# A change to a kernel

A Trainium2 kernel in raw Bass for eight cores. Each change is traced through the code before it is run; then its result is given, and at the end why.

## The inputs

The reference program's inputs, by name, type and shape, before any split over the cores:

~~~text
L0_attn_a_x: float32 [16, 1024, 256]
L0_attn_a_Wq: float32 [256, 128]
L0_attn_a_bq: float32 [128]
L0_attn_a_Wk: float32 [256, 128]
L0_attn_a_bk: float32 [128]
L0_attn_a_Wv: float32 [256, 128]
L0_attn_a_bv: float32 [128]
L0_attn_a_Wg: float32 [256, 128]
L0_attn_a_bg: float32 [128]
L0_attn_a_Wo: float32 [128, 256]
L0_attn_a_bo: float32 [256]
L0_attn_a_gamma: float32 [256]
L0_attn_a_beta: float32 [256]
L0_attn_b_conv_w: float32 [256, 1, 4]
L0_attn_b_conv_b: float32 [256]
L0_attn_b_Win: float32 [256, 80]
L0_attn_b_b_in: float32 [80]
L0_attn_b_Wout: float32 [16, 256]
L0_attn_b_b_out: float32 [256]
L0_attn_b_A_log: float32 [16]
L0_ffn_w_gate: float32 [704, 256]
L0_ffn_w_up: float32 [704, 256]
L0_ffn_w_down: float32 [256, 704]
~~~

## The kernel

This version passes the check below. Parts that the changes do not touch are left out, as marked.

~~~python
from contextlib import ExitStack
import concourse.bass as bass
from concourse import mybir
F32 = mybir.dt.float32
F16 = mybir.dt.float16
BF16 = mybir.dt.bfloat16
I32 = mybir.dt.int32
ALU = mybir.AluOpType
ACT = mybir.ActivationFunctionType
AX_X = mybir.AxisListType.X
P = 128
CORES = 8
QUADRANT = 32
LN_EPS = 1e-5
QBLOCK = 16
# ... lines 16 to 29 left out
class WeightQuantizer:
    GATE, UP, DOWN = range(3)
    def __init__(self, nc, ctx, ident, ident16, w_gate, w_up, w_down, gateT, upT, downT, downT_low, units, floors,
                 peak_bank, turn_banks):
        def sb(name, shape, dtype=F32):
            return ctx.enter_context(nc.sbuf_tensor(f"w_{name}", shape, dtype))
        def sem(name):
            return ctx.enter_context(nc.semaphore(f"w_{name}"))
        self.nc, self.ident, self.ident16 = nc, ident, ident16
        self.w_gate, self.w_up, self.w_down = w_gate, w_up, w_down
        self.gateT, self.upT, self.downT, self.downT_low = gateT, upT, downT, downT_low
        self.units, self.floors = units, floors
# ... lines 42 to 73 left out
    def load_gate(self, sp):
        half, full = P // 2, self.full
# ... lines 76 to 78 left out
        sp.dma_start(gate[0:half, full], self.w_gate[body:self.inter]).then_inc(self.loaded[0], 16)
        sp.dma_start(gate[half:P, full], self.w_up[0:half]).then_inc(self.loaded[0], 16)
# ... lines 81 to 86 left out
    def scales_on_vector(self, dve, j):
        nc = self.nc
        scale, inverse, done = self.blocks(self.scale, j), self.blocks(self.inverse, j), self.SCALE_STEPS * j
        if j == 0:
            nc.vector.tensor_copy(self.ident16[:], self.ident[:]).then_inc(self.peaked, 1)
# ... lines 92 to 100 left out
    def peaks_on_vector(self, dve):
        nc, half = self.nc, P // 2
# ... lines 103 to 112 left out
    def peaks_on_tensor(self, pe):
        pe.wait_ge(self.peaked, self.PEAKED)
        self.nc.tensor.transpose(self.peaks_ps, self.peaks[:], self.ident[:]).then_inc(self.peaks_turned, 1)
# ... lines 116 to 127 left out
    def lifts_on_vector(self, dve):
        nc, unit, inv_unit, units, products, ready = self.nc, self.unit, self.inv_unit, self.units, self.products, self.lift_ready
# ... lines 130 to 132 left out
        nc.vector.memset(self.floors[:, IB:IB + XB], X_LIFT * SCALE_FLOOR).then_inc(ready, 1)
        nc.vector.memset(units[:, 3:4], -0.5).then_inc(ready, 1)
        nc.vector.memset(units[:, 4:5], LN_EPS * X_LIFT ** -2).then_inc(ready, 1)
# ... lines 136 to 138 left out
        nc.vector.tensor_scalar(units[:, 0:1], unit[:, 0:1], 1.0 / (X_LIFT * W_LIFT), None, ALU.mult).then_inc(ready, 1)
        dve.wait_ge(ready, 7)
        nc.vector.tensor_scalar(units[:, 1:2], inv_unit[:, 0:1], -H_LIFT / (X_LIFT * W_LIFT), None, ALU.mult).then_inc(ready, 1)
# ... lines 142 to 190 left out
    def turn_rounds(self):
# ... lines 192 to 194 left out
        for first, count in chunks_of(len(row_tiles), 4):
            for c in range(self.hidden // P):
                turns = [(self.rows(j)[:, m * self.hidden + c * P:m * self.hidden + (c + 1) * P], slice(i * P, (i + 1) * P))
                         for i, (j, m) in enumerate(row_tiles[first:first + count])]
                leaves = []
                for weight, dest, lo, hi in ((self.GATE, self.gateT, 0, edge), (self.UP, self.upT, edge, 2 * edge)):
                    begin, end = max(lo, first * P), min(hi, (first + count) * P)
                    if begin < end:
                        parts = [dest[:, o, c, begin - lo:end - lo] for o in range(2)]
                        leaves.append((weight, slice(begin - first * P, end - first * P), *parts))
                rounds.append((turns, max(j for j, _ in row_tiles[first:first + count]) + 1, leaves))
        D = self.hidden
        for first, count in chunks_of(self.downT.shape[1], 2):
            turns = []
            for c in range(first, first + count):
                at = (c - first) * D
                for i in range(D // P):
                    cols = slice(at + i * P, at + (i + 1) * P)
                    turns.append((self.down[:, i, c * P:(c + 1) * P], cols))
            rounds.append((turns, 3, [(self.DOWN, slice(0, count * D), self.downT[:, first:first + count],
                                       self.downT_low[:, first:first + count])]))
        return rounds
    def highs_through(self, r):
        return sum(len(leaves) for _, _, leaves in self.rounds[:r + 1])
    def lows_through(self, r):
        return self.highs_through(r)
    def bank(self, r):
        return self.turn_banks[:, r % self.turn_banks.shape[1]]
    def shaped(self, ap, like):
        return ap if len(like.shape) == 2 else ap.rearrange("p (a b) -> p a b", b=like.shape[2])
    def turn_on_tensor(self, pe, r):
        turns, jobs, _ = self.rounds[r]
        pe.wait_ge(self.quantized, jobs)
        before = r - self.turn_banks.shape[1]
        if before >= 0:
            pe.wait_ge(self.high_ready, self.highs_through(before))
            pe.wait_ge(self.low_ready, self.lows_through(before))
        for source, cols in turns:
            last = self.nc.tensor.transpose(self.bank(r)[:, cols], source, self.ident[:])
        last.then_inc(self.turned, 1)
    def high_on_scalar(self, act, r):
        act.wait_ge(self.turned, r + 1)
        act.wait_ge(self.lift_ready, self.LIFTED)
        for weight, cols, high, _ in self.rounds[r][2]:
            self.nc.scalar.activation(high, self.shaped(self.bank(r)[:, cols], high), ACT.Identity,
                                      scale=self.lift[:, weight:weight + 1]).then_inc(self.high_ready, 1)
    def low_on_vector(self, dve, r):
        leaves = self.rounds[r][2]
        dve.wait_ge(self.high_ready, self.highs_through(r))
# ... lines 244 to 250 stand in the diff
    G = T * P
    groups = batches * seq // G
    per_batch = seq // G
    DC = D // P
    BASE = 32
    SMALL = 6
# ... lines 257 to 260 left out
    def sb(name, shape):
        return ctx.enter_context(nc.sbuf_tensor(name, shape, F32))
    def sem(name):
        return ctx.enter_context(nc.semaphore(name))
    w_qkg = sb("w_qkg", [P, 3, DC, S])
    w_v = sb("w_v", [P, DC, S])
    w_o = sb("w_o", [P, D])
    b_qkg = sb("b_qkg", [P, 3])
    bv_all = sb("bv_all", [P, S])
    bo_all = sb("bo_all", [P, D])
    gamma_all = sb("gamma_all", [P, D])
    beta_all = sb("beta_all", [P, D])
# ... lines 273 to 280 left out
    norm = sb("norm", [P, T, D])
    residual = sb("residual", [P, 2, T, D])
# ... lines 283 to 287 left out
    masked = sb("masked", [P, SMALL, T, BASE])
    diagonal = sb("diagonal", [P, T, BASE])
    scoresT = sb("scoresT", [P, T, P])
    keys = sb("keys", [P, T, S])
    state = sb("state", [P, 2 * T, S])
    outT = keys[:].rearrange("p t s -> p (t s)")
    y = sb("y", [P, T, D])
    small_ps = banks[:, 0:2].rearrange("p b c -> p (b c)")
    off_ps = banks[:, 2].rearrange("p (t c) -> p t c", t=T)
# ... lines 297 to 302 stand in the diff
    x_loaded = [sem(f"x_loaded{i}") for i in range(2)]
    constants = sem("a_constants")
    bn_ready, x_stats, x_rstd_ready, norm_ready = sem("bn_ready"), sem("x_stats"), sem("x_rstd_ready"), sem("norm_ready")
# ... lines 306 to 311 left out
    masked_ready, diagonal_ready = sem("masked_ready"), sem("diagonal_ready")
    off_ready, scores_ready = sem("off_ready"), sem("scores_ready")
    keys_done, keys_ready, update_done, state_ready = sem("keys_done"), sem("keys_ready"), sem("update_done"), sem("state_ready")
    out_done, outT_ready, y_done, y_ready = sem("out_done"), sem("outT_ready"), sem("y_done"), sem("y_ready")
# ... lines 316 to 318 left out
    x_view = x_in.rearrange("b (h t p) d -> (b h) p t d", t=T, p=P)
# ... lines 320 to 325 left out
    quantizer = quantizer_of(ctx, update_ps, proj_ps)
    PLACES = 4
    ALL = (0, 1, 2)
    turn_places = [(groups, place) for place in range(PLACES)]
# ... lines 330 to 332 left out
    MIDDLE = 4
    def rounds_at(k, place):
        if (k, place) not in turn_places:
# ... lines 336 to 341 stand in the diff
        return x_res[:, bass.ds(n * T + t, 1), :].rearrange("p o d -> p (o d)")
    def sync(sp):
        def load(n, i):
            sp.dma_start(x_res[:, bass.ds(n * T, T), :], x_view[bass.ds(n, 1)].rearrange("o p t d -> p (o t) d")
                         ).then_inc(x_loaded[i], 16)
        load(0, 0)
        load_ident(sp, ident_in)
        for i, w in enumerate((Wq, Wk, Wg)):
            sp.dma_start(w_qkg[:, i], w.rearrange("(c p) s -> p c s", p=P)).then_inc(weights_in, 16)
        sp.dma_start(w_v[:], Wv.rearrange("(c p) s -> p c s", p=P)).then_inc(weights_in, 16)
        for i, b in enumerate((bq, bk, bg)):
            sp.dma_start(b_qkg[:, i:i + 1], b.rearrange("(p o) -> p o", o=1)).then_inc(biases_in, 16)
        sp.dma_start(bv_all[:], bv.partition_broadcast(P)).then_inc(biases_in, 16)
        sp.dma_start(bo_all[:], bo.partition_broadcast(P)).then_inc(bo_in, 16)
        load(1, 1)
        quantizer.load_gate(sp)
        load_masks(sp, masks_in)
        sp.dma_start(beta_all[:], beta.partition_broadcast(P)).then_inc(beta_in, 16)
        quantizer.load_others(sp)
        sp.dma_start(w_o[:], Wo).then_inc(output_in, 16)
        sp.dma_start(gamma_all[:], gamma.partition_broadcast(P)).then_inc(output_in, 16)
        for pair in range(1, groups // 2):
            for i in range(2):
                sp.wait_ge(x_loaded[i], pair * 16)
# ... lines 366 to 371 stand in the diff
        nc.gpsimd.memset(scoresT[:], 0.0).then_inc(constants, 1)
        pool.wait_ge(constants, 4)
        def add_bo(n, p):
# ... lines 375 to 377 left out
            if n >= 2:
                pool.wait_ge(y_ready, n - 1)
            nc.gpsimd.tensor_tensor(residual[:, p], norm[:], broadcast(bo_all[:].unsqueeze(1), [P, T, D]),
                                    ALU.add).then_inc(bo_ready, 1)
        def add_beta(n):
# ... lines 383 to 385 left out
            xn = x_res[:, bass.ds(n * T, T), :]
            nc.gpsimd.tensor_tensor(xn, xn, broadcast(beta_all[:].unsqueeze(1), [P, T, D]),
                                    ALU.add).then_inc(beta_ready, 1)
        def step(k, p, parts=ALL):
            if k == 0:
                add_bo(k, p)
            if live(k - 1, groups):
# ... lines 393 to 397 left out
            if 1 in parts and live(k - 2, groups):
# ... lines 399 to 408 left out
            if live(k + 1, groups):
# ... lines 410 to 420 left out
            if live(k - 1, groups):
                pool.wait_ge(decay_ready, STEPS * k)
            if k >= 1 and live(k, groups):
# ... lines 424 to 426 left out
            if 2 in parts and live(k - 2, groups):
# ... lines 428 to 430 left out
                nc.gpsimd.tensor_tensor(y[:], y[:], broadcast(gamma_all[:].unsqueeze(1), [P, T, D]),
                                        ALU.mult).then_inc(scaled_ready, 1)
            if k == groups:
                add_beta(groups - 1)
# ... lines 435 to 440 stand in the diff
                    pe.wait_ge(k_ready, n + 1)
                    if n >= 1:
                        pe.wait_ge(masked_ready, n)
            else:
                pe.wait_ge(decay_ready, STEPS * n + HALVES * (i - 1) + half + 1)
            if i == SMALL and half == 0 and n >= 1:
                pe.wait_ge(off_ready, n)
            qn, kn = qk[:, p, 0], qk[:, p, 1]
            for c in range(half * T // HALVES, (half + 1) * T // HALVES):
                if i < SMALL:
                    for b in range(P // BASE):
                        t0 = c * P + b * BASE
                        last = nc.tensor.matmul(
                            small_ps[b * BASE:(b + 1) * BASE, (i * T + c) * BASE:(i * T + c + 1) * BASE],
                            kn[:, t0:t0 + BASE], qn[:, t0:t0 + BASE], start=True, stop=True)
# ... lines 456 to 461 left out
                                                qn[:, c * P + t0:c * P + t0 + m], start=True, stop=True)
            last.then_inc(level_done, 1)
        def y_product(n):
# ... lines 465 to 472 stand in the diff
            last.then_inc(y_done, 1)
        def transposes(n, p, c):
            if c == 0:
# ... lines 476 to 478 left out
            for t in range(T):
                last = nc.tensor.transpose(proj_ps[:, c, t * P:(t + 1) * P],
                                           norm[:, t, c * P:(c + 1) * P], ident[:])
# ... lines 482 to 494 left out
        def turn(k, place):
            for i in rounds_at(k, place):
                if i == 0:
                    pe.wait_ge(k_ready, groups)
                    pe.wait_ge(g_ready, groups)
                    pe.wait_ge(v_ready, groups)
                quantizer.turn_on_tensor(pe, i)
        def step(k, p, parts=ALL):
# ... lines 503 to 508 stand in the diff
                level(n, r, 0, 1)
                level(n, r, 1, 0)
                level(n, r, 1, 1)
            if k == 2:
                quantizer.powers_on_tensor(pe)
            if 0 in parts and live(k - 2, groups):
                y_product(k - 2)
            for i in range(2, 8):
                if a and i in (3, 4):
                    transposes(k, p, i - 3)
                for half in range(HALVES):
                    if b:
                        level(n, r, i, half)
                    if a and i == 5:
                        project(2, 1, half, g_done)
                    if a and i == 6:
                        if half == 0:
                            pe.wait_ge(q_ready, k + 1)
                        v_product((2 * half, 2 * half + 1), k, half == 1)
# ... lines 528 to 534 left out
                            pe.wait_ge(normT_ready, DC * k + c + 1)
                            project(0, 2, c, q_done)
                        for c in range(DC):
                            project(1, 0, c, k_done)
# ... lines 539 to 544 stand in the diff
                for c in range(T):
# ... lines 546 to 557 stand in the diff
                    out = out_ps[:, c * P:(c + 1) * P]
                    last = nc.tensor.matmul(out, v[:, r, c], scoresT[:, c], start=True, stop=first)
                    if not first:
                        pe.wait_ge(state_ready, T * n + c)
# ... lines 562 to 564 left out
            if k == 1:
                pe.wait_ge(state_ready, T)
                quantizer.peaks_on_tensor(pe)
        return step
    def scalar(act):
# ... lines 570 to 574 left out
        def step(k, p, parts=ALL):
            if 0 in parts and live(k - 2, groups):
# ... lines 577 to 580 left out
            if live(k, groups):
# ... lines 582 to 607 left out
            if 2 in parts and live(k - 2, groups):
# ... lines 609 to 635 left out
    def vector(dve):
        def decay(n, p, i, half):
            cols = G // HALVES
            here = slice(half * cols, (half + 1) * cols)
            if i == 0:
                dve.wait_ge(level_done, LEVELS * n + half + 1)
# ... lines 642 to 652 left out
            dve.wait_ge(level_done, LEVELS * n + HALVES * i + half + 1)
            dve.wait_ge(decay_ready, STEPS * n + HALVES * (i - 1) + half + 1)
            if i == 7 and half == 0 and n >= 1:
                dve.wait_ge(state_ready, T * n)
# ... lines 657 to 660 left out
        def step(k, p, parts=ALL):
# ... lines 662 to 686 left out
            if c:
# ... lines 688 to 691 left out
                nc.vector.tensor_tensor(y[:], y_ps[:].rearrange("p b (t d) -> p (b t) d", d=D), residual[:, p],
                                        ALU.add).then_inc(y_ready, 1)
                dve.wait_ge(y_ready, k - 1)
# ... lines 695 to 734 left out
            if b:
                dve.wait_ge(level_done, LEVELS * n + HALVES * SMALL)
# ... lines 737 to 740 left out
                nc.vector.tensor_tensor(
                    masked[:], small_ps[:, 0:SMALL * T * BASE].rearrange("p (l t e) -> p l t e", l=SMALL, t=T),
                    broadcast(level_masks[:].unsqueeze(2), [P, SMALL, T, BASE]), ALU.mult).then_inc(masked_ready, 1)
# ... lines 744 to 752 left out
            if live(k, groups):
# ... lines 754 to 758 left out
            if b:
                dve.wait_ge(update_done, n + 1)
                dve.wait_ge(decay_ready, STEPS * n + STEPS)
                for t in range(T):
                    update = update_ps[:, t * S:(t + 1) * S]
                    leaving = state[:, (r * T + t + 1) % (2 * T)]
                    if n >= 1 or t:
                        dve.wait_ge(state_ready, T * n + t)
# ... lines 767 to 771 left out
                    last.then_inc(state_ready, 1)
# ... lines 773 to 776 left out
    programs.ALL, programs.groups, programs.group_tiles, programs.quantizer = ALL, groups, T, quantizer
    programs.later_in, programs.later_loads = later_in, later_loads
    programs.x1_ready, programs.y_ready = x1_ready, y_ready
    programs.masked_ready, programs.off_ready = masked_ready, off_ready
    return programs
class StateSpaceWeights:
    KINDS = 3
    def __init__(self, nc, ctx, conv_w, Win, A_log, Wout):
        def sb(what, shape):
            return ctx.enter_context(nc.sbuf_tensor(f"s_{what}", shape, F32))
        D, self.taps = conv_w.shape[0], conv_w.shape[2]
        self.N = A_log.shape[0]
        self.DC = D // P
        self.E = (Win.shape[1] - self.N) // 2 // self.N
        self.rows = (self.KINDS - 1) * QUADRANT + self.N
        assert self.E == 2
        self.w_in, self.w_mean = sb("w_in", [P, self.DC, Win.shape[1]]), sb("w_mean", [P, self.DC, self.rows])
# ... lines 794 to 796 left out
        self.w_out = sb("w_out", [self.N + 1, D])
        self.loads = 6 + self.DC + self.E
    def load(self, sp, loaded, conv_w, conv_b, Win, b_in, Wout, b_out, A_log):
# ... lines 800 to 804 left out
        for i in range(E):
            sp.dma_start(self.b_pair[:, 0, i:i + 1], b_in[0:N].rearrange("(n o) -> n o", o=1)).then_inc(loaded, 16)
        sp.dma_start(self.b_pair[:, 1:], b_in[N:].rearrange("(k n e) -> n k e", n=N, e=E)).then_inc(loaded, 16)
# ... lines 808 to 814 stand in the diff
    half = inter // 2
    XB, HB = D // QBLOCK, inter // QBLOCK
    B = HB + XB
    W = inter + D
# ... lines 819 to 823 left out
    BANK = banks.shape[2]
# ... lines 825 to 829 left out
    N, TAPS, rows = ssm.N, ssm.taps, ssm.rows
    LEFT = (TAPS - 1) // 2
    RIGHT = TAPS - 1 - LEFT
    per_seq = seq // P
    sequences = tiles // per_seq
    HALF = seq // 2
    per_half = HALF // P
    FLAT = 1e-4
    DELTA, B_ROWS, C_ROWS = (slice(kind * QUADRANT, kind * QUADRANT + N) for kind in range(3))
# ... lines 839 to 847 left out
    def sb(what, shape, dtype=F32):
        return ctx.enter_context(nc.sbuf_tensor(f"f_{what}", shape, dtype))
    def sem(what):
        return ctx.enter_context(nc.semaphore(f"f_{what}"))
    row_sum, mean, squares = sb("row_sum", [P, 2]), sb("mean", [P, 2]), sb("squares", [P, 2])
    rstd, shift, unused = sb("rstd", [P, 2]), sb("shift", [P, 2]), sb("unused", [P, 2, D])
    root = sb("root", [P, 2])
    minus_half, eps = units[:, 3:4], units[:, 4:5]
    t_all, magic, total = sb("t", [P, 2, W]), sb("magic", [P, W]), sb("total", [P, W])
    on_grid = sb("on_grid", [P, W], F16)
    scale, inverse = sb("scale", [P, 2, B]), sb("inverse", [P, B])
    high, low = sb("high", [P, 2, B, 2], BF16), sb("low", [P, 2, B, 2], F16)
    parts = sb("parts", [P, 2, 2, W], F16)
    xT = sb("xT", [P, 2, 2 * DC, P], F16)
    hT_two = (sb("hT", [P, HC, P], F16),
              before.quantizer.magic[:, 0:HC * P // 2].bitcast(F16).rearrange("p (c t) -> p c t", t=P))
    silu = sb("silu", [P, 2, inter])
    both_ps = banks[:, 0:3].rearrange("p b c -> p (b c)")
    gate_ps, up_ps = both_ps[:, 0:inter], both_ps[:, 3 * BANK - inter:3 * BANK]
    hT_ps = banks[:, 7].bitcast(F16).rearrange("p (c t) -> p c t", t=P)
    y_ps = banks[:, 6, 0:D]
    xT_s_ps = banks[:, 5]
    xT_ps = xT_s_ps[:, 0:DC * P].bitcast(F16).rearrange("p (c t) -> p c t", t=P)
    s_T_ps = xT_s_ps[:, DC * P:2 * DC * P].rearrange("p (c t) -> p c t", t=P)
    s_bn, s_mv, s_rstd = sb("s_bn", [P, 6]), sb("s_mv", [P, 2, 2]), sb("s_rstd", [P, 2])
    s_shift = sb("s_shift", [P, 2])
    s_eps, s_minus_one = sb("s_eps", [P, 1]), sb("s_minus_one", [P, 1])
    s_norm = sb("s_norm", [P, 2, D])
    s_normT = sb("s_normT", [P, sequences, DC, LEFT + seq + RIGHT])
    s_conv = sb("s_conv", [P, 2, DC, HALF])
    soft, decay, taylor, b_bar = (before.quantizer.w[0:N, i * HALF:(i + 1) * HALF] for i in range(4))
    state = before.quantizer.w[0:N, 4 * HALF:6 * HALF].rearrange("n (h l) -> n h l", h=2)
    gated = sb("gated", [N + 1, HALF])
# ... lines 881 to 886 stand in the diff
        sem("shift_ready"), sem("norm_ready"))
    peaks, scale_ready, inverse_ready = sem("peaks"), sem("scale_ready"), sem("inverse_ready")
    high_ready, split_ready = sem("high_ready"), sem("split_ready")
# ... lines 890 to 901 left out
        sem("s_T_done"), sem("s_normT_ready"), sem("tap_ready"), sem("conv_step"))
    projected, evacuated, exp_ready, log_ready, soft_ready, decay_ready, taylor_ready = (
        sem("projected"), sem("evacuated"), sem("exp_ready"), sem("log_ready"), sem("soft_ready"),
# ... lines 905 to 910 stand in the diff
    FOLDS = (TAPS - 1) * DC
    SCAN_STEPS = 4
    def live(n):
# ... lines 914 to 920 left out
    def wait_some(eng, semaphore, count):
        if count > 0:
            eng.wait_ge(semaphore, count)
    def tile_of(n):
        return n if n < tiles else n - tiles - GAP
    def x_tile(i):
        return x_res[:, i, :]
# ... lines 928 to 944 left out
    def sync(sp):
        for j in range(tiles // STORE):
            sp.wait_ge(y_added, tiles + j * STORE + STORE)
            sp.dma_start(out_view[j], x_res[:, j * STORE:(j + 1) * STORE, :]).then_inc(stored, 16)
        sp.wait_ge(stored, 16 * (tiles // STORE))
    def gpsimd(pool):
# ... lines 951 to 953 left out
        nc.gpsimd.memset(s_normT[:, :, :, LEFT + seq:], 0.0).then_inc(s_cleared, 1)
        nc.gpsimd.memset(s_conv[:, 1, :, HALF - 1:], 0.0).then_inc(s_cleared, 1)
        nc.gpsimd.memset(gated[:], 1.0).then_inc(s_cleared, 1)
        nc.gpsimd.memset(ssm.w_mean[:], 0.0).then_inc(s_cleared, 1)
        pool.wait_ge(s_cleared, CLEARED)
        def feed_forward(k):
            p = k % 2
            if slot_live(k):
                blocks, t = slot_blocks(k), by_block(t_all[:, p, slot_cols(k)])
                count = blocks.stop - blocks.start
                pool.wait_ge(inverse_ready, slots_through(k))
                nc.gpsimd.tensor_tensor(t, t, broadcast(inverse[:, blocks].unsqueeze(2), [P, count, QBLOCK]),
                                        ALU.mult).then_inc(t_ready, 1)
                pool.wait_ge(high_ready, slots_through(k))
                nc.gpsimd.tensor_tensor(low[:, p, blocks], broadcast(scale[:, p, blocks].unsqueeze(2), [P, count, 2]),
# ... lines 969 to 989 left out
        def step(k):
            if k == span[0]:
                pool.wait_ge(before.quantizer.lift_ready, before.quantizer.LIFTED)
# ... lines 993 to 995 left out
    def tensor(pe):
        def transpose_h(n, first, last_chunk):
            sides = parts[:, (n + H_BEHIND) % 2]
            for c in range(first, min(last_chunk, 2 * whole)):
                o, at = c // whole, c % whole * P
                last = nc.tensor.transpose(hT_ps[:, c - first], sides[:, o, at:at + P], ident16[:])
            if last_chunk == HC:
                for o in range(2):
                    last = nc.tensor.transpose(hT_ps[o * rest:(o + 1) * rest, HC - 1 - first], sides[:, o, whole * P:inter],
                                               ident16[:])
            last.then_inc(hT_done, 1)
        def transpose_x(n):
            sides = parts[:, n % 2]
            for c in range(2 * DC):
                first = inter + c % DC * P
                last = nc.tensor.transpose(xT_ps[:, c], sides[:, c // DC, first:first + P], ident16[:])
# ... lines 1012 to 1018 left out
        def feed_forward(k):
            x, h = k - 2, k - 5
            if x == 0:
                pe.wait_ge(before.masked_ready, before.groups)
# ... lines 1023 to 1028 stand in the diff
                wait_some(pe, xT_ready, through(x - 1))
                wait_some(pe, s_normT_ready, heads_before(k))
                transpose_x(x)
            if live(h):
# ... lines 1033 to 1038 stand in the diff
                wait_some(pe, h_ready, through(x - 1))
                state_space_transpose(k)
# ... lines 1041 to 1053 stand in the diff
                passes = ([(hT[:, o * whole + c], downT[:, c]) for o in range(2) for c in range(whole)]
                          + [(hT[:, 2 * whole], downT[:, whole])]
                          + [(hT[:, c], downT_low[:, c]) for c in range(whole)]
                          + [(hT[0:rest, 2 * whole], downT_low[0:rest, whole])])
                for j, (part, w) in enumerate(passes):
                    last = nc.tensor.matmul(y_ps, part, w, start=j == 0, stop=j == len(passes) - 1)
# ... lines 1060 to 1062 left out
        def state_space_pair(k):
            if k in PAIR_STEP:
# ... lines 1065 to 1067 left out
                for t in range(2):
                    first = ((j % PAIRS) * 2 + t) * P
                    last = nc.tensor.matmul(pair_ps[:, t], gated[:, first:first + P], ssm.w_out[:],
                                            start=True, stop=True)
                last.then_inc(pair_done, 1)
        def state_space_transpose(k):
            i = head_tile(k, 1)
            if i is not None:
# ... lines 1076 to 1078 left out
                for c in range(DC):
                    last = nc.tensor.transpose(s_T_ps[:, c], s_norm[:, i % 2, c * P:(c + 1) * P], ident[:])
                last.then_inc(s_T_done, 1)
        def state_space_project(k):
            if k in PROJECT_STEP:
                u = PROJECT_STEP.index(k)
                if u == 0:
                    pe.wait_ge(s_w_ready, 1)
                    pe.wait_ge(before.y_ready, before.groups)
                pe.wait_ge(conv_step, FOLDS * (u + 1))
                wait_some(pe, gated_ready, u)
                for c in range(DC):
                    last = nc.tensor.matmul(s_ps, ssm.w_mean[:, c], s_conv[:, u % 2, c],
# ... lines 1092 to 1096 left out
    def scalar(act):
        def feed_forward(k):
# ... lines 1099 to 1123 left out
            if live(n):
                act.wait_ge(sum_ready, through(n))
                nc.scalar.activation(mean[:, p:p + 1], row_sum[:, p:p + 1], ACT.Identity,
                                     scale=1.0 / D).then_inc(mean_ready, 1)
            state_space_decays(k)
            n = k - 2
            if live(n):
                act.wait_ge(gate_done, through(n))
                wait_some(act, h_ready, through(n - 2))
                nc.scalar.activation(silu[:, p], gate_ps, ACT.Silu, scale=units[:, 0:1]).then_inc(silu_ready, 1)
# ... lines 1134 to 1156 left out
            if live(n):
                act.wait_ge(squares_ready, through(n))
                nc.scalar.activation(root[:, p:p + 1], squares[:, p:p + 1], ACT.Identity, bias=eps,
                                     scale=X_LIFT ** -2 / D).then_inc(var_ready, 1)
        def row_sums(n):
            if live(n):
                if n < tiles:
                    act.wait_ge(before.x1_ready, n // before.group_tiles + 1)
# ... lines 1165 to 1177 left out
        def state_space_projections(k):
            if k in LOG_STEP:
# ... lines 1180 to 1183 left out
                nc.scalar.activation(soft, s_ps[DELTA], ACT.Abs, bias=ssm.b_mean[:, 0:1]).then_inc(evacuated, 1)
# ... lines 1185 to 1201 left out
        def first_tap(k):
            if k in TAP_STEP:
# ... lines 1204 to 1207 left out
                for c in range(DC):
                    nc.scalar.activation(s_conv[:, h, c, 0:cols], s_normT[:, s, c, h * HALF:h * HALF + cols], ACT.Identity,
                                         scale=ssm.tap[:, c, 0:1], bias=ssm.conv_b[:, c:c + 1]).then_inc(tap_ready, 1)
# ... lines 1211 to 1218 left out
        def step(k):
            if k == span[0]:
                act.wait_ge(before.later_in, before.later_loads)
                nc.scalar.activation(a[:], ssm.a_log[:], ACT.Exp).then_inc(s_a_ready, 1)
# ... lines 1223 to 1226 left out
    def vector(dve):
        def weights():
            dve.wait_ge(before.later_in, before.later_loads)
            dve.wait_ge(s_cleared, CLEARED)
            nc.vector.tensor_copy(ssm.w_mean[:, :, DELTA], ssm.w_in[:, :, 0:N]).then_inc(s_w_step, 1)
# ... lines 1232 to 1239 left out
            nc.vector.tensor_tensor(ssm.b_mean[:], ssm.b_pair[:, :, 0], ssm.b_pair[:, :, 1], ALU.add).then_inc(s_w_step, 1)
            dve.wait_ge(s_w_step, W_STEPS)
            nc.vector.tensor_scalar(ssm.b_mean[:], ssm.b_mean[:], 1.0 / ssm.E, None, ALU.mult).then_inc(s_w_ready, 1)
# ... lines 1243 to 1265 left out
        def feed_forward(k):
            p, r = k % 2, 1 - k % 2
            t, before = t_all[:, p], t_all[:, r]
# ... lines 1269 to 1328 left out
            if late:
# ... lines 1330 to 1333 left out
                shape = [P, past_s.stop - past_s.start, QBLOCK // 2, 2]
# ... lines 1335 to 1342 left out
        def fold_taps(k):
            if k in PROJECT_STEP:
# ... lines 1345 to 1347 left out
                for tap in range(1, TAPS):
                    for c in range(DC):
                        wait_some(dve, conv_step, FOLDS * u + (tap - 2) * DC + c + 1)
                        sums = s_conv[:, h, c, 0:cols]
                        nc.vector.scalar_tensor_tensor(sums, s_normT[:, s, c, h * HALF + tap:h * HALF + tap + cols],
                                                       ssm.tap[:, c, tap:tap + 1], sums, ALU.mult, ALU.add).then_inc(conv_step, 1)
# ... lines 1354 to 1358 left out
        def scan(k):
            if k in SCAN_STEP:
# ... lines 1361 to 1366 left out
                nc.vector.scalar_tensor_tensor(b_bar, s_ps[B_ROWS], ssm.b_mean[:, 1:2], b_bar,
                                               ALU.add, ALU.mult).then_inc(scan_step, 1)
                dve.wait_ge(scan_step, done + 3)
                before = state[:, 0, HALF - 1:HALF] if u % 2 else 0.0
                nc.vector.tensor_tensor_scan(state[:, u % 2], decay, b_bar, before, ALU.mult, ALU.add).then_inc(scan_step, 1)
                dve.wait_ge(scan_step, done + 4)
                wait_some(dve, pair_done, PAIRS * u)
                nc.vector.scalar_tensor_tensor(gated[0:N], s_ps[C_ROWS], ssm.b_mean[:, 2:3], state[:, u % 2],
# ... lines 1375 to 1384 left out
def hybrid_block(nc, inputs, level_masks_in, ident_in, out):
    x = inputs["L0_attn_a_x"]
    batches, seq, D = x.shape
    tiles = batches * seq // P
    inter = inputs["L0_ffn_w_gate"].shape[0]
    out_view = out.rearrange("b (h t p) d -> (b h) p t d", t=2, p=P)
    with ExitStack() as ctx:
# ... lines 1392 to 1397 stand in the diff
        downT_low = ctx.enter_context(nc.sbuf_tensor("downT_low", [P, -(-inter // P), D], F16))
        units = ctx.enter_context(nc.sbuf_tensor("units", [P, 5], F32))
        floors = ctx.enter_context(nc.sbuf_tensor("floors", [P, (inter + D) // QBLOCK], F32))
        level_masks = ctx.enter_context(nc.sbuf_tensor("level_masks_sb", list(level_masks_in.shape), F32))
        conv_w, conv_b, Win, b_in, Wout, b_out, A_log = (
            inputs["L0_attn_b_" + w] for w in ("conv_w", "conv_b", "Win", "b_in", "Wout", "b_out", "A_log"))
        ssm = StateSpaceWeights(nc, ctx, conv_w, Win, A_log, Wout)
        parts = (gateT, upT, downT, downT_low, units, floors)
        def quantizer_of(inner, peak_bank, turn_banks):
            return WeightQuantizer(nc, inner, ident, ident16, inputs["L0_ffn_w_gate"], inputs["L0_ffn_w_up"],
                                   inputs["L0_ffn_w_down"], *parts, peak_bank, turn_banks)
        def load_ident(sp, loaded):
            sp.dma_start(ident[:], ident_in).then_inc(loaded, 16)
        def load_masks(sp, loaded):
            sp.dma_start(level_masks[:], level_masks_in).then_inc(loaded, 16)
        def load_state_space(sp, loaded):
# ... lines 1414 to 1422 stand in the diff
        turns = [("attention", k, attention.ALL) for k in range(first, last - 2)]
        for k in range(fill, drain + 1):
            turns += [("attention", *late[i]) for i, before in enumerate(BEFORE) if before == k - fill]
            turns.append(("layers", k, None))
        def run(attend, forward):
            for layer, k, parts in turns:
                if layer == "attention":
                    attend(k, k % 2, parts)
                else:
                    forward(k)
        with nc.Block() as block:
            @block.sync
            def _(sp):
                attention.sync(sp)
                layers.sync(sp)
            @block.gpsimd
            def _(pool):
                run(attention.gpsimd(pool), layers.gpsimd(pool))
            @block.tensor
            def _(pe):
                run(attention.tensor(pe), layers.tensor(pe))
            @block.scalar
            def _(act):
                run(attention.scalar(act), layers.scalar(act))
            @block.vector
            def _(dve):
                run(attention.vector(dve), layers.vector(dve))
# ... lines 1450 to 1456 left out
def kernel(**inputs):
# ... lines 1458 to 1466 left out
    per_core = x.shape[0] // CORES
    for name in inputs:
        shape = (per_core,) + x.shape[1:] if name == x_name else arrays[name].shape
        args[name] = nc.dram_tensor(name, shape, F32, kind="ExternalInput").ap()
    arrays["level_masks"], arrays["identity"] = level_mask_table(), np.eye(P, dtype=np.float32)
    consts = [nc.dram_tensor(n, arrays[n].shape, F32, kind="ExternalInput").ap() for n in ("level_masks", "identity")]
    out = nc.dram_tensor("out", args[x_name].shape, F32, kind="ExternalOutput").ap()
# ... lines 1474 to 1477 left out
~~~

## The check

Each version is built for the chip and then run in the instruction-level simulator with its race detector on. The run must end, and the outputs must be finite and agree with the reference within bounds. A version can fail by a data race, a semaphore race, a deadlock, NaN or inf, wrong values, a read of memory that it has not written, or a refusal by the build. The simulator fills memory that was never written with NaN and refuses most reads of bytes that still belong to an earlier tile.

## Change 1, to the kernel above

~~~diff
--- before.py
+++ after.py
@@ -244,7 +244,10 @@
         for weight, cols, high, low in leaves:
             self.nc.vector.scalar_tensor_tensor(low, self.shaped(self.bank(r)[:, cols], high), self.lift[:, weight:weight + 1], high,
                                                 ALU.mult, ALU.subtract).then_inc(self.low_ready, 1)
-def gated_attention(nc, ctx, banks, ident, level_masks, load_ident, load_masks, load_state_space, later_loads, quantizer_of, x_in, x_res, Wq, bq, Wk, bk, Wv, bv, Wg, bg, Wo, bo, gamma, beta):
+def idle_products(nc, zeros, out, count):
+    for _ in range(count):
+        nc.tensor.matmul(out, zeros[:, 0:out.shape[0]], zeros[:], start=True, stop=True)
+def gated_attention(nc, ctx, banks, zeros, ident, level_masks, load_ident, load_masks, load_state_space, later_loads, quantizer_of, x_in, x_res, Wq, bq, Wk, bk, Wv, bv, Wg, bg, Wo, bo, gamma, beta):
     batches, seq, D = x_in.shape
     S = Wq.shape[1]
     T = 4
@@ -297,6 +300,8 @@
     y_ps, proj_ps = banks[:, 3:5], banks[:, 5:8]
     keys_ps = out_ps = y_ps[:, 0, :]
     update_ps = y_ps[:, 1, :]
+    idle_keys_ps, idle_update_ps = keys_ps[:, 0:2 * P], update_ps[:, 0:2 * P]
+    zeros_ready = sem("zeros_ready")
     ident_in, masks_in, weights_in, biases_in, bo_in, beta_in, output_in, later_in = (
         sem("ident_in"), sem("masks_in"), sem("a_weights_in"), sem("a_biases_in"), sem("bo_in"), sem("beta_in"),
         sem("a_output_in"), sem("later_in"))
@@ -336,6 +341,10 @@
             return ()
         i = turn_places.index((k, place))
         return range(i * rounds // len(turn_places), (i + 1) * rounds // len(turn_places))
+    START_IDLE = 56
+    LEVEL_IDLE = {(0, 1, 0): 16, (0, 5, 0): 20, (0, 7, 1): 4, (1, 7, 1): 4, (2, 7, 1): 4,
+                  (3, 5, 0): 10, (3, 6, 1): 10, (3, 7, 1): 6}
+    KEYS_IDLE, TURNED_IDLE, SCORES_IDLE, OUT_IDLE = [3, 3, 3, 12], 4, [4, 4, 4, 1], [0, 0, 0, 14]
     span = (-1, groups + 2)
     WEIGHTS, BIASES, OUTPUT = 16 * 4, 16 * 4, 16 * 2
     def tile(n, t):
@@ -366,6 +375,7 @@
                 load(pair * 2 + i, i)
         load_state_space(sp, later_in)
     def gpsimd(pool):
+        nc.gpsimd.memset(zeros[:], 0.0).then_inc(zeros_ready, 1)
         nc.gpsimd.memset(minus_half[:], -0.5).then_inc(constants, 1)
         nc.gpsimd.memset(eps[:], LN_EPS).then_inc(constants, 1)
         nc.gpsimd.memset(minus_one[:], -1.0).then_inc(constants, 1)
@@ -435,6 +445,10 @@
         return step
     def tensor(pe):
         def level(n, p, i, half):
+            if (n, i, half) in LEVEL_IDLE:
+                if n >= 1:
+                    pe.wait_ge(y_ready, n)
+                idle_products(nc, zeros, idle_keys_ps, LEVEL_IDLE[n, i, half])
             if i == 0:
                 if half == 0:
                     pe.wait_ge(q_ready, n + 1)
@@ -465,8 +479,9 @@
             if n == 0:
                 pe.wait_ge(output_in, OUTPUT)
                 pe.wait_ge(quantizer.lift_ready, 1)
+            pe.wait_ge(state_ready, T * n + T)
+            idle_products(nc, zeros, idle_update_ps, OUT_IDLE[n])
             pe.wait_ge(outT_ready, n + 1)
-            pe.wait_ge(state_ready, T * n + T)
             for t in range(T):
                 last = nc.tensor.matmul(y_ps[:, t // 2, (t % 2) * D:(t % 2 + 1) * D],
                                         outT[:, t * P:(t + 1) * P], w_o[:], start=True, stop=True)
@@ -503,6 +518,8 @@
             a, b = live(k, groups), live(k - 1, groups)
             n, r = k - 1, 1 - p
             if k == 0:
+                pe.wait_ge(zeros_ready, 1)
+                idle_products(nc, zeros, idle_keys_ps, START_IDLE)
                 pe.wait_ge(ident_in, 16)
             if b:
                 level(n, r, 0, 0)
@@ -539,6 +556,9 @@
                 if i >= 8 - PLACES:
                     turn(k, i - 8 + PLACES)
             if b:
+                if n >= 1:
+                    pe.wait_ge(y_ready, n)
+                idle_products(nc, zeros, idle_keys_ps, KEYS_IDLE[n])
                 pe.wait_ge(decay_ready, STEPS * n + STEPS)
                 if n >= 1:
                     pe.wait_ge(y_ready, n)
@@ -546,12 +566,14 @@
                     last = nc.tensor.transpose(keys_ps[:, c * P:(c + 1) * P], qk[:, r, 1, c * P:(c + 1) * P], ident[:])
                 last.then_inc(keys_done, 1)
             if b:
+                idle_products(nc, zeros, idle_update_ps, TURNED_IDLE)
                 pe.wait_ge(keys_ready, n + 1)
                 for c in range(T):
                     last = nc.tensor.matmul(update_ps[:, c * S:(c + 1) * S], keys[:, c], v[:, r, c],
                                             start=True, stop=True)
                 last.then_inc(update_done, 1)
             if b:
+                idle_products(nc, zeros, idle_keys_ps, SCORES_IDLE[n])
                 pe.wait_ge(scores_ready, n + 1)
                 for c in range(T):
                     first = r == 0 and c == 0
@@ -808,7 +830,7 @@
         sp.dma_start(self.a_log[:], A_log.rearrange("(n o) -> n o", o=1)).then_inc(loaded, 16)
         sp.dma_start(self.w_out[0:N], Wout).then_inc(loaded, 16)
         sp.dma_start(self.w_out[N:N + 1], b_out.rearrange("(o d) -> o d", o=1)).then_inc(loaded, 16)
-def feed_forwards_and_state_space(nc, ctx, banks, before, ident, ident16, x_res, gateT, upT, downT, downT_low, units, floors, ssm, seq, out_view):
+def feed_forwards_and_state_space(nc, ctx, banks, zeros, before, ident, ident16, x_res, gateT, upT, downT, downT_low, units, floors, ssm, seq, out_view):
     tiles, D = x_res.shape[1], x_res.shape[2]
     inter = gateT.shape[3]
     DC = D // P
@@ -881,6 +903,7 @@
     a, flat, a_neg, a_inv, a_flat, not_flat = (sb(w, [N, 1]) for w in ("a", "flat", "a_neg", "a_inv", "a_flat", "not_flat"))
     square_scale, square_bias, flat_rest = sb("square_scale", [N, 1]), sb("square_bias", [N, 1]), sb("flat_rest", [N, 1])
     b_neg, decay_bias = sb("b_neg", [N, 1]), sb("decay_bias", [N, 1])
+    idle_ps = banks[3 * QUADRANT:, 3, 0:2 * P]
     s_ps, pair_ps = banks[0:rows, 3], banks[:, 4].rearrange("p (t d) -> p t d", t=2)
     sum_ready, mean_ready, squares_ready, var_ready, root_ready, shift_ready, norm_ready = (
         sem("sum_ready"), sem("mean_ready"), sem("squares_ready"), sem("var_ready"), sem("root_ready"),
@@ -905,6 +928,11 @@
         sem("decay_ready"), sem("taylor_ready"))
     scan_step, gated_ready, pair_done, pair_added = (
         sem("scan_step"), sem("gated_ready"), sem("pair_done"), sem("pair_added"))
+    PARTS_IDLE = {3: 8, 18: 12}
+    GATE_IDLE = {1: 18, 2: 7, 10: 6, 12: 12, 13: 9, 14: 10, 19: 4, 20: 34, 21: 26, 22: 4, 24: 9, 25: 12}
+    NORM_IDLE = {16: 12, 17: 5, 18: 2}
+    FIRST_H_IDLE = {16: 3, 17: 3, 18: 10, 35: 7, 36: 7, 37: 7}
+    LAST_H_IDLE = {16: 5, 17: 5, 18: 3, 35: 3, 36: 4, 37: 3}
     span = (-3, turns + Y_BEHIND - 1)
     CLEARED = 7
     W_STEPS, A_STEPS, BIAS_STEPS = 5, 11, 3
@@ -1023,6 +1051,7 @@
                 pe.wait_ge(before.off_ready, before.groups)
                 pe.wait_ge(before.quantizer.high_ready, before.quantizer.highs_through(before.quantizer.last))
                 pe.wait_ge(before.quantizer.low_ready, before.quantizer.lows_through(before.quantizer.last))
+            idle_products(nc, zeros, idle_ps, PARTS_IDLE.get(x, 0))
             if slot_live(x):
                 pe.wait_ge(parts_ready, slots_through(x))
             if live(x):
@@ -1033,6 +1062,9 @@
                 wait_some(pe, hT_ready, 2 * through(h - 1))
                 transpose_h(h, 0, HT_FIRST)
             if live(x):
+                if x == 1:
+                    pe.wait_ge(before.y_ready, before.groups)
+                idle_products(nc, zeros, idle_ps, GATE_IDLE.get(x, 0))
                 pe.wait_ge(xT_ready, through(x))
                 wait_some(pe, silu_ready, through(x - 1))
                 project(x, gateT, gate_ps, 0, BANK)
@@ -1041,13 +1073,16 @@
                 project(x, gateT, gate_ps, BANK, inter)
                 project(x, upT, up_ps, 0, edge).then_inc(gate_done, 1)
             else:
+                idle_products(nc, zeros, idle_ps, NORM_IDLE.get(x, 0))
                 state_space_transpose(k)
             if live(h):
+                idle_products(nc, zeros, idle_ps, FIRST_H_IDLE.get(x, 0))
                 pe.wait_ge(hT_ready, 2 * through(h) - 1)
                 transpose_h(h, HT_FIRST, HC)
             if live(x):
                 project(x, upT, up_ps, edge, inter).then_inc(up_done, 1)
             if live(h):
+                idle_products(nc, zeros, idle_ps, LAST_H_IDLE.get(x, 0))
                 pe.wait_ge(hT_ready, 2 * through(h))
                 wait_some(pe, y_added, through(h - 1))
                 hT = hT_two[h % 2]
@@ -1392,6 +1427,7 @@
         x_res = ctx.enter_context(nc.sbuf_tensor("x_res", [P, tiles, D], F32))
         ident = ctx.enter_context(nc.sbuf_tensor("ident_sb", [P, P], F32))
         ident16 = ctx.enter_context(nc.sbuf_tensor("ident16", [P, P], F16))
+        zeros = ctx.enter_context(nc.sbuf_tensor("zeros", [P, 2 * P], F16))
         gateT = ctx.enter_context(nc.sbuf_tensor("gateT", [P, 2, D // P, inter], F16))
         upT = ctx.enter_context(nc.sbuf_tensor("upT", [P, 2, D // P, inter], F16))
         downT = ctx.enter_context(nc.sbuf_tensor("downT", [P, -(-inter // P), D], F16))
@@ -1414,9 +1450,9 @@
             ssm.load(sp, loaded, conv_w, conv_b, Win, b_in, Wout, b_out, A_log)
         banks = ctx.enter_context(nc.psum_tensor("banks", [P, 8, 512], F32))
         attention = gated_attention(
-            nc, ctx, banks, ident, level_masks, load_ident, load_masks, load_state_space, 16 * ssm.loads, quantizer_of, x, x_res,
+            nc, ctx, banks, zeros, ident, level_masks, load_ident, load_masks, load_state_space, 16 * ssm.loads, quantizer_of, x, x_res,
             *(inputs["L0_attn_a_" + w] for w in ("Wq", "bq", "Wk", "bk", "Wv", "bv", "Wg", "bg", "Wo", "bo", "gamma", "beta")))
-        layers = feed_forwards_and_state_space(nc, ctx, banks, attention, ident, ident16, x_res, *parts, ssm, seq, out_view)
+        layers = feed_forwards_and_state_space(nc, ctx, banks, zeros, attention, ident, ident16, x_res, *parts, ssm, seq, out_view)
         (first, last), (fill, drain) = attention.span, layers.span
         BEFORE = (1, 4, 5, 6, 7)
         late = [(last - 2, attention.ALL), *((last - 1, (part,)) for part in attention.ALL), (last, attention.ALL)]
~~~

### Trace

1. Hunks in order.
- `idle_products` is new: `count` matmuls from `zeros`, `start=True, stop=True`. `gated_attention` takes `zeros`.
- `idle_keys_ps` is bank 3 columns 0:256, `idle_update_ps` is bank 4 columns 0:256; semaphore `zeros_ready`.
- Idle tables for attention.
- Pool clears `zeros` first and increments `zeros_ready`.
- `level`: optional idle into bank 3 after a `y_ready` wait for n >= 1.
- `y_product`: the `state_ready` wait moves before `outT_ready`; idle into bank 4 between them.
- PE step k == 0: wait `zeros_ready`, 56 idles into bank 3.
- Before the keys transposes: `y_ready` wait, idles into bank 3. Before the updates: idles into bank 4. Before the out products: idles into bank 3.
- Layers: parameter `zeros`, `idle_ps` = partitions 96:128 of bank 3, columns 0:256, five tables, five call sites, one `y_ready` wait at x == 1.
- `zeros` is an F16 [128, 256] SBUF tensor; both calls pass it.

2. Operand legality. In attention `out` is [128, 256], so the stationary is `zeros[:, 0:128]` and the moving side [128, 256]: K = 128, M = 128, N = 256, 1 KiB of fp32 inside one 2 KiB bank. In the layers `out` is [32, 256] from partition 96, stationary [128, 32]. Partition 96 is a legal column tile, and `small_ps[b * BASE:(b + 1) * BASE, ...]` with b = 3 writes there with the same K = 128. F16 inputs into F32 PSUM are already used by the feed-forward products. The new calls match the new signatures position by position.

3. Who writes `zeros` before the first read? Pool: `nc.gpsimd.memset(zeros[:], 0.0).then_inc(zeros_ready, 1)`. PE executes `pe.wait_ge(zeros_ready, 1)` at k == 0, ahead of `START_IDLE`. `level` runs only with b, so k >= 1. All later idles follow on PE. The memset does not touch `constants`, so `pool.wait_ge(constants, 4)` keeps its count. One increment meets one threshold. The tensor adds 512 bytes per partition; the SBUF total cannot be formed because allocations are left out.

4. Bank 3 in the first trip, k = 1, n = 0. `KEYS_IDLE` has four entries, so groups is taken as 4. `LEVEL_IDLE` (0,1,0), (0,5,0), (0,7,1) and `KEYS_IDLE[0]` write bank 3 with no wait. Does anyone read bank 3 by then? The keys transposes, out products and y products are its producers, and the first of them comes after `KEYS_IDLE[0]`. Transposes and projections use `proj_ps`, banks 5:8, and levels 0 to 5 use banks 0 and 1. Nothing is outstanding.

5. `TURNED_IDLE`, bank 4, n = 0: its users are updates, y, and the quantizer's peaks. `peaks_on_tensor` is issued at the end of the k == 1 step, later than these idles. At k = 2, could idles strike bank 4 while the lifts are still read? The y product in that step waits `quantizer.lift_ready` >= 1 for n == 0 and then overwrites all of bank 4 itself (t = 2, 3). The exact instruction behind that first increment is left out, but the idles come after that same wait and after the y write, so they add no earlier access. Then `pe.wait_ge(y_ready, n)` with n = 1 stands before the keys transposes, so DVE's read of y(0) is over.

6. `SCORES_IDLE`, bank 3, with no wait of its own. Is the keys evacuation still reading bank 3? PE has passed `pe.wait_ge(keys_ready, n + 1)` before the update matmuls, and the idles follow them. The reader of `keys_ps` is what raises `keys_ready`; the copy lines are left out, yet PE's out products write the same bank behind that wait. DVE may be reading `update_ps` at this time, but that is bank 4, a different bank.

7. Middle trip, k = 3, n = 2. `y_product(1)` waits `state_ready` 8 and `outT_ready` 2, so bank 3's out(1) is evacuated and bank 4's update(1) consumed. The y product writes both; DVE reads both in one add that raises `y_ready` to 2. `level(2,7,1)` waits `y_ready` 2, then writes bank 3. `KEYS_IDLE[2]` waits the same. `TURNED_IDLE` writes bank 4 with both conditions already met.

8. Last trip, n = 3 at k = 4: `level(3,5,0)` waits `y_ready` 3. Can this earlier wait deadlock? `y_product(2)` is issued after levels 0 and 1 and before the `range(2, 8)` loop, so its `y_done` does not depend on the wait. A cycle would need DVE to wait for level 5 of n = 3 before its y add. In the printed order the add stands in `if c:`, before the masked block that waits `level_done` for the levels under `SMALL`; the decay call sites are left out. The residual for group 2 belongs to earlier Pool work. No printed line makes the cycle.

9. `OUT_IDLE[3]` = 14 in `y_product(3)`: `state_ready` 16 means all of update(3) has been consumed, so bank 4 is free while out(3) in bank 3 is still being evacuated. The moved wait changes only the order of two waits that PE needs anyway.

10. Layers, quadrant 3 of bank 3. `rows` is 64 + N and `DELTA`, `B_ROWS`, `C_ROWS` start at 0, 32 and 64, so with N up to 32 `s_ps` ends by partition 96. ACT and DVE may read `s_ps` while PE idles. The Trainium skill's PSUM page states that collisions are per bank × 32-partition quadrant and that different quadrants of one bank ran clean; it also gives the zero region as that bank times the quadrants written. So an idle's `start=True` clears nothing of `s_ps`.

11. Is attention's last y still read on partitions 96:128? The first idle is `GATE_IDLE` at x = 1 (k = 3), behind `pe.wait_ge(before.y_ready, before.groups)`. `PARTS_IDLE` starts at x = 3; the other tables start at 16. The tables point to 16 tiles and a gap of 3, so live(1) holds.

12. Can that wait hang? `fill` is -3 and `BEFORE` is (1,4,5,6,7): attention step groups + 1 is placed before layer steps k = 1, 2 and 3, part by part, so `y_product(3)` precedes k = 1 on PE. DVE's add lies in one of those parts, before its own layer step 3. DVE's intervening layer steps need PE work of no later step as far as printed, for example `x = k - 2` on PE beside ACT's `n = k - 2` for `gate_done`.

13. Accumulation groups: the sites lie between whole calls (`project`, transposes, down passes), and none is inside an open group in bank 3 or 4. Out products start and finish after `SCORES_IDLE`.

14. Weighing. No fault follows from the printed lines. The riskiest new accesses are the layers' idles in bank 3, closed by the quadrant split and the x == 1 `y_ready` wait; next are the earlier `y_ready` waits in `level`, whose partner sits early in DVE's step. Remaining doubt lies in the unseen DVE order and the SBUF total. The forecast is a pass.

Verdict before the run: it passes the check (chance of passing: 86 in 100).

### Result

The version passed the check. It also gave the right result on a Trainium2 chip.

## Why change 1 passed

A near version failed with a data race:

~~~text
PsumBankConflict: PSUM bank conflict (core 0): DVE READ(banks) and the earlier PE WRITE(banks) both use PSUM bank 1, partitions 0-31, and nothing orders them: the earlier instruction is PE instruction #251 and engine DVE is only synchronized with PE instructions through #248.
Prior Instruction I-960 :  PE Matmult out=[dt.float32@banks_set+768:[[4096, 128], [1, 256]]] in=[dt.float16@zeros_set:[[256, 128], [1, 256]], dt.float16@zeros_set:[[256, 128], [1, 128]]] start_tensor_calc=True stop_tensor_calc=True tile_size=(128, 128) tile_position=(0, 0) 
[cut]
~~~

From that version to this one (the hunks that bear on the fault; 4 others are left out):

~~~diff
--- before.py
+++ after.py
@@ -298,9 +298,9 @@
     small_ps = banks[:, 0:2].rearrange("p b c -> p (b c)")
     off_ps = banks[:, 2].rearrange("p (t c) -> p t c", t=T)
-    idle_ps = small_ps[:, SMALL * T * BASE:]
-    zeros_ready = sem("zeros_ready")
     y_ps, proj_ps = banks[:, 3:5], banks[:, 5:8]
     keys_ps = out_ps = y_ps[:, 0, :]
     update_ps = y_ps[:, 1, :]
+    idle_keys_ps, idle_update_ps = keys_ps[:, 0:2 * P], update_ps[:, 0:2 * P]
+    zeros_ready = sem("zeros_ready")
     ident_in, masks_in, weights_in, biases_in, bo_in, beta_in, output_in, later_in = (
         sem("ident_in"), sem("masks_in"), sem("a_weights_in"), sem("a_biases_in"), sem("bo_in"), sem("beta_in"),
@@ -446,5 +446,8 @@
     def tensor(pe):
         def level(n, p, i, half):
-            idle_products(nc, zeros, idle_ps, LEVEL_IDLE.get((n, i, half), 0))
+            if (n, i, half) in LEVEL_IDLE:
+                if n >= 1:
+                    pe.wait_ge(y_ready, n)
+                idle_products(nc, zeros, idle_keys_ps, LEVEL_IDLE[n, i, half])
             if i == 0:
                 if half == 0:
@@ -477,7 +480,7 @@
                 pe.wait_ge(output_in, OUTPUT)
                 pe.wait_ge(quantizer.lift_ready, 1)
-            idle_products(nc, zeros, idle_ps, OUT_IDLE[n])
+            pe.wait_ge(state_ready, T * n + T)
+            idle_products(nc, zeros, idle_update_ps, OUT_IDLE[n])
             pe.wait_ge(outT_ready, n + 1)
-            pe.wait_ge(state_ready, T * n + T)
             for t in range(T):
                 last = nc.tensor.matmul(y_ps[:, t // 2, (t % 2) * D:(t % 2 + 1) * D],
@@ -554,5 +557,7 @@
                     turn(k, i - 8 + PLACES)
             if b:
-                idle_products(nc, zeros, idle_ps, KEYS_IDLE[n])
+                if n >= 1:
+                    pe.wait_ge(y_ready, n)
+                idle_products(nc, zeros, idle_keys_ps, KEYS_IDLE[n])
                 pe.wait_ge(decay_ready, STEPS * n + STEPS)
                 if n >= 1:
@@ -562,5 +567,5 @@
                 last.then_inc(keys_done, 1)
             if b:
-                idle_products(nc, zeros, idle_ps, TURNED_IDLE)
+                idle_products(nc, zeros, idle_update_ps, TURNED_IDLE)
                 pe.wait_ge(keys_ready, n + 1)
                 for c in range(T):
@@ -569,5 +574,5 @@
                 last.then_inc(update_done, 1)
             if b:
-                idle_products(nc, zeros, idle_ps, SCORES_IDLE[n])
+                idle_products(nc, zeros, idle_keys_ps, SCORES_IDLE[n])
                 pe.wait_ge(scores_ready, n + 1)
                 for c in range(T):
@@ -899,4 +904,5 @@
     square_scale, square_bias, flat_rest = sb("square_scale", [N, 1]), sb("square_bias", [N, 1]), sb("flat_rest", [N, 1])
     b_neg, decay_bias = sb("b_neg", [N, 1]), sb("decay_bias", [N, 1])
+    idle_ps = banks[3 * QUADRANT:, 3, 0:2 * P]
     s_ps, pair_ps = banks[0:rows, 3], banks[:, 4].rearrange("p (t d) -> p t d", t=2)
     sum_ready, mean_ready, squares_ready, var_ready, root_ready, shift_ready, norm_ready = (
@@ -1057,4 +1063,6 @@
                 transpose_h(h, 0, HT_FIRST)
             if live(x):
+                if x == 1:
+                    pe.wait_ge(before.y_ready, before.groups)
                 idle_products(nc, zeros, idle_ps, GATE_IDLE.get(x, 0))
                 pe.wait_ge(xT_ready, through(x))
~~~

The added products are harmless only where no other engine can be reading their bank × quadrant. The Trainium skill's PSUM page says that different addresses in one bank and quadrant still collide.

In the near version `idle_ps = small_ps[:, SMALL * T * BASE:]` starts at 6 × 4 × 32 = 768, which is bank 1 from column 256. This is the `banks_set+768` of the message. Its columns are free, but `masked` reads `small_ps[:, 0:SMALL * T * BASE]`, which ends in columns 0:256 of bank 1. That is likely the DVE read. DVE had synchronised through PE #248, and idle product #251 had no wait against it. The exact call site is not pinned.

The passing version moves the products to banks 3 and 4 and places them where earlier readers are known to be done. For n >= 1 `pe.wait_ge(y_ready, n)` precedes the level and keys products, so DVE's `y_ps` add of group n − 1 is over; for n = 0 there is no earlier group. `pe.wait_ge(state_ready, T * n + T)` precedes `OUT_IDLE`. `TURNED_IDLE` follows the keys transposes on PE, and `SCORES_IDLE` follows the `keys_ready` wait.

In the layers `banks[3 * QUADRANT:, 3, 0:2 * P]` uses partitions 96:128, outside `banks[0:rows, 3]`, after the x == 1 `y_ready` wait.

The trace in hindsight. The forecast was right. Steps 5 to 7 decided attention: `y_ready`, `keys_ready` and `state_ready` stand between the readers of banks 3 and 4 and the new writes. Steps 10 and 11 did the same for the layers. Recounted: `state_ready` 8 for n = 1 and 16 for n = 3, x = 1 at k = 3, and attention step 5 in parts before layer steps 1, 2 and 3.

Step 8 rested on unseen decay call sites, step 12 on unseen DVE step order, step 6 on the unseen keys copy, step 3 on an unformed SBUF total, and step 4 took groups as 4. The pass settles the builder's space check and the feared wait cycles; the chip run also gave the right result.

To carry over. When filler matmuls are added, check every other engine's accesses to the output's whole PSUM bank × quadrant, not just its columns, and for each filler call find what orders each of those accesses before or after it, such as a wait.
